# Spreading the expert down-projection over five PSUM banks, with new waits between the up, down and accumulate steps of both MoE layers

A Trainium2 kernel in raw Bass, reviewed for correctness before it was run.

## The reference

~~~python
import numpy as np
import jax
import jax.numpy as jnp
def _softmax(x, axis=-1):
    return jax.nn.softmax(x, axis=axis)
def _gelu(x):
    return jax.nn.gelu(x, approximate=True)
def _silu(x):
    return jax.nn.silu(x)
def _sigmoid(x):
    return jax.nn.sigmoid(x)
def _layernorm(x, axis=-1, eps=1e-05):
    m = jnp.mean(x, axis=axis, keepdims=True)
    v = jnp.var(x, axis=axis, keepdims=True)
    return (x - m) / jnp.sqrt(v + eps)
def _scatter_add(tgt, idx, src, axis=0):
    return tgt.at[idx].add(src)
def _segment_sum(src, seg, n):
    return jax.ops.segment_sum(src, seg, n)
kernel_name = 'mk_vit_tower_cls_d2_tok_img768_r4_66144b'
def setup_inputs(seed: int=0):
    np.random.seed(seed)
    _w = jnp.asarray
    def _rec_inputs():
        import jax
        import jax.numpy as jnp
        _rk = jax.random.key(seed)
        x = -0.00016672 + 0.999947 * jax.random.normal(jax.random.fold_in(_rk, 1), (32, 3, 64, 64), jnp.float32)
        cls_tok = 0.02 * jax.random.normal(jax.random.fold_in(_rk, 5), (1, 1, 192), jnp.float32)
        return (x, cls_tok)
    x, cls_tok = _rec_inputs()
    def _L0_tok_setup():
        import jax, jax.numpy as jnp
        import numpy as np
        PATCH = 16
        def _unfold_patches(x):
            B, C, H, W = x.shape
            gh, gw = (H // PATCH, W // PATCH)
            x = x.reshape(B, C, gh, PATCH, gw, PATCH)
            x = x.transpose(0, 2, 4, 1, 3, 5)
            return x.reshape(B, gh * gw, C * PATCH * PATCH)
        key = jax.random.key(seed)
        k1, k2, k3 = jax.random.split(key, 3)
        x = jax.random.normal(k1, (64, 3, 96, 96), dtype=jnp.float32)
        in_feat = 3 * PATCH * PATCH
        W = jax.random.normal(k2, (192, in_feat), dtype=jnp.float32) * (1.0 / np.sqrt(in_feat))
        b = jax.random.normal(k3, (192,), dtype=jnp.float32) * 0.01
        return {'x': x, 'W': W, 'b': b}
    _L0_tok_all = _L0_tok_setup()
    _L0_tok_in = {k: v for k, v in _L0_tok_all.items() if k in ('W', 'b')}
    del _L0_tok_all
    def _L0_attn_setup():
        import jax, jax.numpy as jnp
        import numpy as np
        B, N, C, H = (8, 256, 192, 12)
        D = C // H
        SCALE = D ** (-0.5)
        key = jax.random.key(seed)
        ks = jax.random.split(key, 5)
        s = lambda k, sh, fan: jax.random.normal(k, sh, jnp.float32) * fan ** (-0.5)
        return {'x': jax.random.normal(ks[0], (B, N, C), jnp.float32), 'w_qkv': s(ks[1], (C, 3 * C), C), 'b_qkv': jnp.zeros((3 * C,), jnp.float32), 'w_l': s(ks[2], (H, H), H), 'b_l': jnp.zeros((H,), jnp.float32), 'w_w': s(ks[3], (H, H), H), 'b_w': jnp.zeros((H,), jnp.float32), 'w_proj': s(ks[4], (C, C), C), 'b_proj': jnp.zeros((C,), jnp.float32)}
    _L0_attn_all = _L0_attn_setup()
    _L0_attn_in = {k: v for k, v in _L0_attn_all.items() if k in ('w_qkv', 'b_qkv', 'w_l', 'b_l', 'w_w', 'b_w', 'w_proj', 'b_proj')}
    del _L0_attn_all
    def _L0_ffn_setup():
        import jax, jax.numpy as jnp
        import numpy as np
        E = 16
        K = 4
        H = 192
        I = 384
        LIMIT = 7.0
        ALPHA = 1.702
        EPS = 1e-05
        def rmsnorm(x, scale):
            xf = x.astype(jnp.float32)
            inv = jax.lax.rsqrt(jnp.mean(xf * xf, axis=-1, keepdims=True) + EPS)
            return (xf * inv).astype(x.dtype) * scale
        def swiglu(x, limit=LIMIT, alpha=ALPHA):
            x_glu = x[..., ::2]
            x_lin = x[..., 1::2]
            x_glu = jnp.minimum(x_glu, limit)
            x_lin = jnp.clip(x_lin, -limit, limit)
            return x_glu * jax.nn.sigmoid(alpha * x_glu) * (x_lin + 1.0)
        key = jax.random.key(seed)
        ks = jax.random.split(key, 7)
        s = 0.02
        return {'x': jax.random.normal(ks[0], (2, 256, H), dtype=jnp.float32), 'norm_scale': jnp.ones((H,), dtype=jnp.float32), 'gate_w': jax.random.normal(ks[1], (E, H), dtype=jnp.float32) * s, 'gate_b': jnp.zeros((E,), dtype=jnp.float32), 'mlp1_w': jax.random.normal(ks[2], (E, 2 * I, H), dtype=jnp.float32) * s, 'mlp1_b': jax.random.normal(ks[3], (E, 2 * I), dtype=jnp.float32) * s, 'mlp2_w': jax.random.normal(ks[4], (E, H, I), dtype=jnp.float32) * s, 'mlp2_b': jax.random.normal(ks[5], (E, H), dtype=jnp.float32) * s}
    _L0_ffn_all = _L0_ffn_setup()
    _L0_ffn_in = {k: v for k, v in _L0_ffn_all.items() if k in ('norm_scale', 'gate_w', 'gate_b', 'mlp1_w', 'mlp1_b', 'mlp2_w', 'mlp2_b')}
    del _L0_ffn_all
    def _L1_attn_setup():
        import jax, jax.numpy as jnp
        import numpy as np
        B, S, D = (8, 1024, 192)
        NB = D // 3
        def _quat_rotate(h_blocks, biv):
            norm_b = jnp.maximum(jnp.linalg.norm(biv, axis=-1, keepdims=True), 1e-08)
            half = norm_b * 0.5
            w = jnp.cos(half)[..., 0]
            s = (jnp.sin(half) / norm_b)[..., 0]
            qx = s * biv[..., 2]
            qy = -s * biv[..., 1]
            qz = s * biv[..., 0]
            vx, vy, vz = (h_blocks[..., 0], h_blocks[..., 1], h_blocks[..., 2])
            tx = 2.0 * (qy * vz - qz * vy)
            ty = 2.0 * (qz * vx - qx * vz)
            tz = 2.0 * (qx * vy - qy * vx)
            rx = vx + w * tx + (qy * tz - qz * ty)
            ry = vy + w * ty + (qz * tx - qx * tz)
            rz = vz + w * tz + (qx * ty - qy * tx)
            return jnp.stack([rx, ry, rz], axis=-1)
        key = jax.random.key(seed)
        ks = jax.random.split(key, 6)
        x = jax.random.normal(ks[0], (B, S, D), jnp.float32)
        Wb = jax.random.normal(ks[1], (D, NB * 3), jnp.float32) * 0.02
        bb = jnp.zeros((NB * 3,), jnp.float32)
        Wd = jax.random.normal(ks[2], (D, 1), jnp.float32) * 0.02
        bd = jnp.full((1,), 1.4, jnp.float32)
        Wi = jax.random.normal(ks[3], (D, D), jnp.float32) * 0.02
        bi = jax.random.normal(ks[4], (D,), jnp.float32) * 0.02
        gamma = jnp.ones((D,), jnp.float32)
        beta = jnp.zeros((D,), jnp.float32)
        return dict(x=x, Wb=Wb, bb=bb, Wd=Wd, bd=bd, Wi=Wi, bi=bi, gamma=gamma, beta=beta)
    _L1_attn_all = _L1_attn_setup()
    _L1_attn_in = {k: v for k, v in _L1_attn_all.items() if k in ('Wb', 'bb', 'Wd', 'bd', 'Wi', 'bi', 'gamma', 'beta')}
    del _L1_attn_all
    def _L1_ffn_setup():
        import jax, jax.numpy as jnp
        import numpy as np
        D_MODEL = 192
        D_FF = 768
        NUM_EXPERTS = 8
        EXPERT_CAPACITY = 256
        key = jax.random.key(seed)
        k0, k1, k2, k3 = jax.random.split(key, 4)
        hidden_states = jax.random.normal(k0, (2, 256, D_MODEL), dtype=jnp.float32)
        router_w = jax.random.normal(k1, (D_MODEL, NUM_EXPERTS), dtype=jnp.float32) * D_MODEL ** (-0.5)
        wi = jax.random.normal(k2, (NUM_EXPERTS, D_MODEL, D_FF), dtype=jnp.float32) * D_MODEL ** (-0.5)
        wo = jax.random.normal(k3, (NUM_EXPERTS, D_FF, D_MODEL), dtype=jnp.float32) * D_FF ** (-0.5)
        return {'hidden_states': hidden_states, 'router_w': router_w, 'wi': wi, 'wo': wo}
    _L1_ffn_all = _L1_ffn_setup()
    _L1_ffn_in = {k: v for k, v in _L1_ffn_all.items() if k in ('router_w', 'wi', 'wo')}
    del _L1_ffn_all
    return {'x': x, 'cls_tok': cls_tok, 'L0_tok_W': _L0_tok_in['W'], 'L0_tok_b': _L0_tok_in['b'], 'L0_attn_w_qkv': _L0_attn_in['w_qkv'], 'L0_attn_b_qkv': _L0_attn_in['b_qkv'], 'L0_attn_w_l': _L0_attn_in['w_l'], 'L0_attn_b_l': _L0_attn_in['b_l'], 'L0_attn_w_w': _L0_attn_in['w_w'], 'L0_attn_b_w': _L0_attn_in['b_w'], 'L0_attn_w_proj': _L0_attn_in['w_proj'], 'L0_attn_b_proj': _L0_attn_in['b_proj'], 'L0_ffn_norm_scale': _L0_ffn_in['norm_scale'], 'L0_ffn_gate_w': _L0_ffn_in['gate_w'], 'L0_ffn_gate_b': _L0_ffn_in['gate_b'], 'L0_ffn_mlp1_w': _L0_ffn_in['mlp1_w'], 'L0_ffn_mlp1_b': _L0_ffn_in['mlp1_b'], 'L0_ffn_mlp2_w': _L0_ffn_in['mlp2_w'], 'L0_ffn_mlp2_b': _L0_ffn_in['mlp2_b'], 'L1_attn_Wb': _L1_attn_in['Wb'], 'L1_attn_bb': _L1_attn_in['bb'], 'L1_attn_Wd': _L1_attn_in['Wd'], 'L1_attn_bd': _L1_attn_in['bd'], 'L1_attn_Wi': _L1_attn_in['Wi'], 'L1_attn_bi': _L1_attn_in['bi'], 'L1_attn_gamma': _L1_attn_in['gamma'], 'L1_attn_beta': _L1_attn_in['beta'], 'L1_ffn_router_w': _L1_ffn_in['router_w'], 'L1_ffn_wi': _L1_ffn_in['wi'], 'L1_ffn_wo': _L1_ffn_in['wo']}
def reference(x, cls_tok, L0_tok_W, L0_tok_b, L0_attn_w_qkv, L0_attn_b_qkv, L0_attn_w_l, L0_attn_b_l, L0_attn_w_w, L0_attn_b_w, L0_attn_w_proj, L0_attn_b_proj, L0_ffn_norm_scale, L0_ffn_gate_w, L0_ffn_gate_b, L0_ffn_mlp1_w, L0_ffn_mlp1_b, L0_ffn_mlp2_w, L0_ffn_mlp2_b, L1_attn_Wb, L1_attn_bb, L1_attn_Wd, L1_attn_bd, L1_attn_Wi, L1_attn_bi, L1_attn_gamma, L1_attn_beta, L1_ffn_router_w, L1_ffn_wi, L1_ffn_wo):
    import jax
    import jax.numpy as jnp
    def _L0_tok_ref(x, W, b):
        import jax, jax.numpy as jnp
        import numpy as np
        PATCH = 16
        def _unfold_patches(x):
            B, C, H, W = x.shape
            gh, gw = (H // PATCH, W // PATCH)
            x = x.reshape(B, C, gh, PATCH, gw, PATCH)
            x = x.transpose(0, 2, 4, 1, 3, 5)
            return x.reshape(B, gh * gw, C * PATCH * PATCH)
        patches = _unfold_patches(x)
        return jnp.einsum('blk,ek->ble', patches, W) + b
    def _L0_attn_ref(x, w_qkv, b_qkv, w_l, b_l, w_w, b_w, w_proj, b_proj):
        import jax, jax.numpy as jnp
        import numpy as np
        B, N, C, H = (8, 256, 192, 12)
        D = C // H
        SCALE = D ** (-0.5)
        Bq, Nq, Cq = x.shape
        qkv = (x @ w_qkv + b_qkv).reshape(Bq, Nq, 3, H, D).transpose(2, 0, 3, 1, 4)
        q, k, v = (qkv[0] * SCALE, qkv[1], qkv[2])
        attn = jnp.einsum('bhnd,bhmd->bhnm', q, k)
        attn = jnp.einsum('bhnm,hg->bgnm', attn, w_l) + b_l[None, :, None, None]
        attn = jax.nn.softmax(attn, axis=-1)
        attn = jnp.einsum('bhnm,hg->bgnm', attn, w_w) + b_w[None, :, None, None]
        out = jnp.einsum('bhnm,bhmd->bnhd', attn, v).reshape(Bq, Nq, Cq)
        return out @ w_proj + b_proj
    def _L0_ffn_ref(x, norm_scale, gate_w, gate_b, mlp1_w, mlp1_b, mlp2_w, mlp2_b):
        import jax, jax.numpy as jnp
        import numpy as np
        E = 16
        K = 4
        H = 192
        I = 384
        LIMIT = 7.0
        ALPHA = 1.702
        EPS = 1e-05
        def rmsnorm(x, scale):
            xf = x.astype(jnp.float32)
            inv = jax.lax.rsqrt(jnp.mean(xf * xf, axis=-1, keepdims=True) + EPS)
            return (xf * inv).astype(x.dtype) * scale
        def swiglu(x, limit=LIMIT, alpha=ALPHA):
            x_glu = x[..., ::2]
            x_lin = x[..., 1::2]
            x_glu = jnp.minimum(x_glu, limit)
            x_lin = jnp.clip(x_lin, -limit, limit)
            return x_glu * jax.nn.sigmoid(alpha * x_glu) * (x_lin + 1.0)
        B, T, _ = x.shape
        t = rmsnorm(x, norm_scale)
        g = jnp.einsum('bth,eh->bte', t, gate_w) + gate_b
        top_vals, top_idx = jax.lax.top_k(g, K)
        route_w = jax.nn.softmax(top_vals, axis=-1)
        t_flat = t.reshape(B * T, H)
        idx_flat = top_idx.reshape(B * T, K)
        w_flat = route_w.reshape(B * T, K)
        onehot = jax.nn.one_hot(idx_flat, E, dtype=t_flat.dtype)
        comb = jnp.einsum('nke,nk->ne', onehot, w_flat)
        h = jnp.einsum('nh,ech->nec', t_flat, mlp1_w) + mlp1_b
        a = swiglu(h)
        y = jnp.einsum('nec,ehc->neh', a, mlp2_w) + mlp2_b
        out_flat = jnp.einsum('neh,ne->nh', y, comb)
        return x + out_flat.reshape(B, T, H)
    def _L1_attn_ref(x, Wb, bb, Wd, bd, Wi, bi, gamma, beta):
        import jax, jax.numpy as jnp
        import numpy as np
        B, S, D = (8, 1024, 192)
        NB = D // 3
        def _quat_rotate(h_blocks, biv):
            norm_b = jnp.maximum(jnp.linalg.norm(biv, axis=-1, keepdims=True), 1e-08)
            half = norm_b * 0.5
            w = jnp.cos(half)[..., 0]
            s = (jnp.sin(half) / norm_b)[..., 0]
            qx = s * biv[..., 2]
            qy = -s * biv[..., 1]
            qz = s * biv[..., 0]
            vx, vy, vz = (h_blocks[..., 0], h_blocks[..., 1], h_blocks[..., 2])
            tx = 2.0 * (qy * vz - qz * vy)
            ty = 2.0 * (qz * vx - qx * vz)
            tz = 2.0 * (qx * vy - qy * vx)
            rx = vx + w * tx + (qy * tz - qz * ty)
            ry = vy + w * ty + (qz * tx - qx * tz)
            rz = vz + w * tz + (qx * ty - qy * tx)
            return jnp.stack([rx, ry, rz], axis=-1)
        b, s, d = x.shape
        nb = d // 3
        biv = (x @ Wb + bb).reshape(b, s, nb, 3)
        dec = jax.nn.sigmoid(x @ Wd + bd)
        inj = x @ Wi + bi
        biv_t = jnp.swapaxes(biv, 0, 1)
        dec_t = jnp.swapaxes(dec, 0, 1)
        inj_t = jnp.swapaxes(inj, 0, 1)
        h0 = jnp.zeros((b, d), x.dtype)
        def step(h, ins):
            bv, dc, ij = ins
            rot = _quat_rotate(h.reshape(b, nb, 3), bv).reshape(b, d)
            h_next = dc * rot + ij
            return (h_next, h_next)
        _, hs = jax.lax.scan(step, h0, (biv_t, dec_t, inj_t))
        hs = jnp.swapaxes(hs, 0, 1)
        mu = jnp.mean(hs, axis=-1, keepdims=True)
        var = jnp.var(hs, axis=-1, keepdims=True)
        y = (hs - mu) / jnp.sqrt(var + 1e-05) * gamma + beta
        return y + x
    def _L1_ffn_ref(hidden_states, router_w, wi, wo):
        import jax, jax.numpy as jnp
        import numpy as np
        D_MODEL = 192
        D_FF = 768
        NUM_EXPERTS = 8
        EXPERT_CAPACITY = 256
        B, S, d = hidden_states.shape
        E = router_w.shape[1]
        x = hidden_states.reshape(-1, d)
        logits = x.astype(jnp.float32) @ router_w.astype(jnp.float32)
        probs = jax.nn.softmax(logits, axis=-1).astype(x.dtype)
        p = jnp.max(probs, axis=-1)
        e_idx = jnp.argmax(probs, axis=-1)
        mask = jax.nn.one_hot(e_idx, E, dtype=x.dtype)
        token_priority = jnp.cumsum(mask[:, None, :], axis=-2)[:, 0, :]
        mask = mask * (token_priority <= EXPERT_CAPACITY).astype(x.dtype)
        combine = mask * p[:, None]
        def body(acc, ew):
            Wi_e, Wo_e, w_e = ew
            h = jax.nn.relu(x @ Wi_e) @ Wo_e
            return (acc + w_e[:, None] * h, None)
        out, _ = jax.lax.scan(body, jnp.zeros_like(x), (wi, wo, combine.T))
        return out.reshape(B, S, d)
    h = _L0_tok_ref(x, L0_tok_W, L0_tok_b)
    h = jnp.concatenate([jnp.broadcast_to(cls_tok, (h.shape[0], 1, h.shape[2])), h], axis=1)
    h = h + _L0_attn_ref(_layernorm(h, axis=-1), L0_attn_w_qkv, L0_attn_b_qkv, L0_attn_w_l, L0_attn_b_l, L0_attn_w_w, L0_attn_b_w, L0_attn_w_proj, L0_attn_b_proj)
    h = h + _L0_ffn_ref(_layernorm(h, axis=-1), L0_ffn_norm_scale, L0_ffn_gate_w, L0_ffn_gate_b, L0_ffn_mlp1_w, L0_ffn_mlp1_b, L0_ffn_mlp2_w, L0_ffn_mlp2_b)
    h = h + _L1_attn_ref(_layernorm(h, axis=-1), L1_attn_Wb, L1_attn_bb, L1_attn_Wd, L1_attn_bd, L1_attn_Wi, L1_attn_bi, L1_attn_gamma, L1_attn_beta)
    h = h + _L1_ffn_ref(_layernorm(h, axis=-1), L1_ffn_router_w, L1_ffn_wi, L1_ffn_wo)
    return h
_drawn_inputs = setup_inputs
def setup_inputs(seed=0):
    import zlib
    import numpy as np
    out = dict(_drawn_inputs(seed))
    spreads = {'L0_attn_b_qkv': (0.0, 0.1),
     'L0_attn_b_l': (0.0, 0.8),
     'L0_attn_b_w': (0.0, 0.1),
     'L0_attn_b_proj': (0.0, 0.1),
     'L0_ffn_norm_scale': (1.0, 0.6),
     'L0_ffn_gate_b': (0.0, 0.711),
     'L1_attn_bb': (0.0, 0.1),
     'L1_attn_gamma': (1.0, 0.2),
     'L1_attn_beta': (0.0, 0.1)}
    factors = {'L0_ffn_gate_w': 3.778,
     'L0_ffn_mlp1_w': 3.262,
     'L0_ffn_mlp1_b': 8.0,
     'L0_ffn_mlp2_w': 3.211,
     'L0_ffn_mlp2_b': 8.0}
    for name, (base, spread) in spreads.items():
        noise = np.random.default_rng([zlib.crc32(name.encode()), seed]).standard_normal(out[name].shape)
        drawn = base * np.exp(spread * noise) if base else spread * noise
        out[name] = jnp.asarray(drawn.astype(out[name].dtype))
    for name, factor in factors.items():
        out[name] = (out[name] * factor).astype(out[name].dtype)
    return out
~~~

## The kernel before

This version passed the check below.

Parts that the change does not touch are left out, as marked.

~~~python
from contextlib import ExitStack
import concourse.bass as bass
from concourse import mybir
F32 = mybir.dt.float32
F32R = mybir.dt.float32r
ALU = mybir.AluOpType
ACT = mybir.ActivationFunctionType
AX_X = mybir.AxisListType.X
IMAGES, PATCHES, DIM = 32, 16, 192
SEQ = PATCHES + 1
TOKENS = IMAGES * SEQ
IMG_TILE = 7
TILE = IMG_TILE * SEQ
NTILES = -(-IMAGES // IMG_TILE)
TILE_IMGS = [min(IMG_TILE, IMAGES - IMG_TILE * i) for i in range(NTILES)]
ROWS = [n * SEQ for n in TILE_IMGS]
HALF = TOKENS // 2
KA, KB = 128, DIM - 128
PIX = 768
PIXC = PIX // 128
HEADS, HDIM = 12, 16
HG = HEADS // 2
HROWS = HG * SEQ
# ... lines 24 to 28 left out
NBLK = DIM // 3
LIMIT = 7.0
EPS = 1e-5
PI = 3.14159265358979
TWO_PI_HI = 6.28125
TWO_PI_LO = 2 * PI - TWO_PI_HI
MAGIC = 12582912.0
# ... lines 36 to 48 left out
RW, RW_COLS = layout([
    ("ones", 128), ("bv", DIM), ("bw", HEADS * SEQ), ("b2", DIM)])
def build(nc, xp, tokw, rows, pk1, pk2, w0, w1, out):
    ctx = ExitStack()
    with ctx:
        def sb(name, shape, dt=F32, stack=ctx):
            return stack.enter_context(nc.sbuf_tensor(name, shape, dt))
        def sem(name):
            return ctx.enter_context(nc.semaphore(name))
# ... lines 58 to 78 left out
        count = sb("count", [128, NTILES])
        comb = sb("comb", [128, NTILES, E0])
        eps_t = sb("eps_t", [128, 1])
        hpi_t = sb("hpi_t", [128, 1])
# ... lines 83 to 90 left out
        raw2 = [sb(f"raw2_{k}", [128, W2C1]) for k in range(2)]
        w1_hi = [sb(f"w1_hi{k}", [128, 2 * W1C], F32R) for k in range(2)]
        w1_lo = [sb(f"w1_lo{k}", [128, 2 * W1C], F32R) for k in range(2)]
        early = ExitStack()
        pk1_sb = sb("pk1_sb", [128, PK1_COLS], stack=early)
# ... lines 96 to 129 left out
        scan.close()
        hid_hi = [sb(f"hid_hi{k}", [128, C1, TOKENS], F32R) for k in range(2)]
        hid_lo = [sb(f"hid_lo{k}", [128, C1, TOKENS], F32R) for k in range(2)]
        w2_hi = [sb(f"w2_hi{k}", [128, W2C1], F32R) for k in range(2)]
        w2_lo = [sb(f"w2_lo{k}", [128, W2C1], F32R) for k in range(2)]
        lin = sb("lin", [128, C0, TOKENS])
        glu = sb("glu", [128, C0, TOKENS])
        gact = sb("gact", [128, C0, TOKENS])
        aval = sb("aval", [128, C0, TOKENS])
        ps = ctx.enter_context(nc.psum_tensor("ps", [128, 8, 512], F32))
        def p1(name, r=128):
# ... lines 141 to 148 left out
        def tile_cols(i):
            return slice(TILE * i, TILE * i + ROWS[i])
        tokw_in, rows_in, pk1_in, pk2_in, ident_in = (sem(n) for n in ("tokw_in", "rows_in", "pk1_in", "pk2_in", "ident_in"))
        xp_in = [sem(f"xp_in{i}") for i in range(NTILES)]
        cleared = sem("cleared")
        tok_mm, h0_ready = sem("tok_mm"), sem("h0_ready")
        ln = [dict(stat=sem(f"ln{k}_stat"), mean=sem(f"ln{k}_mean"), sd=sem(f"ln{k}_sd"), rs=sem(f"ln{k}_rs"),
                   xn=sem(f"ln{k}_xn")) for k in range(5)]
        tr = [dict(mm=sem(f"tr{k}_mm"), act=sem(f"tr{k}_act"), dve=sem(f"tr{k}_dve")) for k in range(5)]
        qk_mm, q_ready, k_ready, v_mm, v_ready = (sem(n) for n in ("qk_mm", "q_ready", "k_ready", "v_mm", "v_ready"))
        qg_dve, qg_act, sc_mm, lg_ready = (sem(n) for n in ("qg_dve", "qg_act", "sc_mm", "lg_ready"))
        smax_ready, lg_shift, exp_ready, ssum_ready, srec_ready, prob_ready = (
            sem(n) for n in ("smax_ready", "lg_shift", "exp_ready", "ssum_ready", "srec_ready", "prob_ready"))
        wmix_ready, mix_mm, abd_ready, proj_mm, h1_ready = (
            sem(n) for n in ("wmix_ready", "mix_mm", "abd_ready", "proj_mm", "h1_ready"))
        ssq_ready, rms_sd, rms_rs, t_ready = (sem(n) for n in ("ssq_ready", "rms_sd", "rms_rs", "t_ready"))
        xhi = [sem(f"xhi{k}") for k in range(2)]
        xlo = [sem(f"xlo{k}") for k in range(2)]
        xhl = [sem(f"xhl{k}") for k in range(2)]
        rt = [dict(mm=sem(f"rt{k}_mm"), step=sem(f"rt{k}_step"), shift=sem(f"rt{k}_shift"), exp=sem(f"rt{k}_exp"),
                   comb=sem(f"rt{k}_comb")) for k in range(2)]
        b1_ready, hx_ready, hb_ready, bw_in = (sem(n) for n in ("b1_ready", "hx_ready", "hb_ready", "bw_in"))
        ct_mm, ct_ready, b2_mm, base_ready = (sem(n) for n in ("ct_mm", "ct_ready", "b2_mm", "base_ready"))
        moe = [dict(raw1=[sem(f"m{k}_raw1_{j}") for j in range(2)], raw2=[sem(f"m{k}_raw2_{j}") for j in range(2)],
                    **{n: sem(f"m{k}_{n}") for n in ("w1_hi", "w1_lo", "w2_hi", "w2_lo", "up", "glu", "lin", "clamp",
                                                     "gact", "aval", "hid_hi", "hid_lo", "down", "y")})
               for k in range(2)]
        wall_mm, bvec_ready, dec_ready, inj_ready = (sem(n) for n in ("wall_mm", "bvec_ready", "dec_ready", "inj_ready"))
        nsq_ready, norm_ready, ang_ready, sin_ready, rot_step, scan_step, scan_done = (
            sem(n) for n in ("nsq_ready", "norm_ready", "ang_ready", "sin_ready", "rot_step", "scan_step", "scan_done"))
        base2_ready, hz_act, hz_dve, ht_mm, ht_ready, h3_ready = (
            sem(n) for n in ("base2_ready", "hz_act", "hz_dve", "ht_mm", "ht_ready", "h3_ready"))
        stored = sem("stored")
        LAYERS = [
            dict(E=E0, C=C0, W2=W2C0, dram=w0, s=moe[0]),
            dict(E=E1, C=C1, W2=W2C1, dram=w1, s=moe[1]),
        ]
        def periods(eng, n_experts, period):
            period(0, 0, 0, 0, True, True)
            period(1, 1, 0, 1, True, True)
            with eng.Fori(0, n_experts // 2 - 2) as i:
                period(2 * i + 2, 0, i + 1, 2, True, True)
                period(2 * i + 3, 1, i + 1, 2, True, True)
            period(n_experts - 2, 0, n_experts // 2 - 1, 2, True, False)
            period(n_experts - 1, 1, n_experts // 2 - 1, 2, True, False)
            period(n_experts, 0, n_experts // 2, 2, False, False)
        block = ctx.enter_context(nc.Block())
        @block.sync
        def _(sp):
            sp.dma_start(tokw_sb[:], tokw.rearrange("p (c d) -> p c d", d=DIM)).then_inc(tokw_in, 16)
            for i in range(NTILES):
                cols = slice(PIXC * TILE * i, PIXC * (TILE * i + ROWS[i]))
                sp.dma_start(xp_sb[:, cols], xp[:, cols]).then_inc(xp_in[i], 16)
                if i == 0:
                    sp.dma_start(rows_sb[:], rows).then_inc(rows_in, 16)
            def load1(layer, dram, e, k):
                sp.dma_start(raw1[k][:], dram[bass.ds(e, 1), :, 0:2 * W1C].rearrange("a p c -> (a p) c"))\
                  .then_inc(layer["s"]["raw1"][k], 16)
            def load2(layer, dram, e, k):
                n = layer["W2"]
                sp.dma_start(raw2[k][:, 0:n], dram[bass.ds(e, 1), :, 2 * W1C:2 * W1C + n].rearrange("a p c -> (a p) c"))\
                  .then_inc(layer["s"]["raw2"][k], 16)
            for n, layer in enumerate(LAYERS):
                s = layer["s"]
                for k in range(2):
                    if n:
                        sp.wait_ge(LAYERS[0]["s"]["w1_hi"], 2 * (E0 - 1 + k))
                        sp.wait_ge(LAYERS[0]["s"]["w1_lo"], 2 * (E0 - 1 + k))
                    load1(layer, layer["dram"], k, k)
                    if n:
                        sp.wait_ge(LAYERS[0]["s"]["w2_hi"], E0 - 1 + k)
                        sp.wait_ge(LAYERS[0]["s"]["w2_lo"], E0 - 1 + k)
                    load2(layer, layer["dram"], k, k)
                with sp.Fori(0, layer["E"] // 2 - 1) as i:
                    for k in range(2):
                        sp.wait_ge(s["w1_hi"], 4 * i + 2 * k + 2)
                        sp.wait_ge(s["w1_lo"], 4 * i + 2 * k + 2)
                        load1(layer, layer["dram"], 2 * i + 2 + k, k)
                        sp.wait_ge(s["w2_hi"], 2 * i + k + 1)
# ... lines 228 to 234 left out
        def _(act):
# ... lines 236 to 258 left out
            def split_w1(layer, e, k, pair, reused):
                s = layer["s"]
                act.wait_ge(s["raw1"][k], 16 * pair + 16)
                if reused:
                    act.wait_ge(s["up"], 6 * e - 6)
                for a in (0, W1C):
                    act.activation(w1_hi[k][:, a:a + W1C], raw1[k][:, a:a + W1C], ACT.Copy).then_inc(s["w1_hi"], 1)
            def split_w2(layer, e, k, pair, reused):
                s = layer["s"]
                act.wait_ge(s["raw2"][k], 16 * pair + 16)
                if reused:
                    act.wait_ge(s["down"], NTILES * e - NTILES)
                act.activation(w2_hi[k][:, 0:layer["W2"]], raw2[k][:, 0:layer["W2"]], ACT.Copy).then_inc(s["w2_hi"], 1)
            root(0)
# ... lines 273 to 286 left out
            for n in range(5):
# ... lines 288 to 291 left out
                if n:
                    act.wait_ge(lg_shift, n)
                    act.activation(prob[0:HROWS, n - 1, :], lg[0:HROWS, n - 1, :], ACT.Exp).then_inc(exp_ready, 1)
            split_w1(LAYERS[0], 0, 0, 0, False)
            split_w1(LAYERS[0], 1, 1, 0, False)
            evac_transposed(1, 0)
            root(1)
# ... lines 299 to 302 left out
            def exps(k, E):
                act.wait_ge(rt[k]["shift"], 1)
                act.activation(gexp[:, :, 0:E], gexp[:, :, 0:E], ACT.Exp).then_inc(rt[k]["exp"], 1)
            def period0(p, k, pair, age, has_up, has_next):
                layer, s = LAYERS[0], moe[0]
                def linear(j):
                    act.wait_ge(s["up"], 6 * p + 2 * j + 2)
                    if age:
                        act.wait_ge(s["aval"], C0 * p - C0 + j + 1)
                    slot = 2 * ((2 * j + 1) % 3)
                    act.activation(lin[:, j, :].rearrange("p (a b) -> p a b", a=2), ps[:, slot:slot + 2, 0:HALF],
                                   ACT.Identity, bias=b1x[:, bass.ds(6 * p + 3 + j, 1)]).then_inc(s["lin"], 1)
                def gated(j):
                    act.wait_ge(s["glu"], C0 * p + j + 1)
                    if age:
                        act.wait_ge(s["aval"], C0 * p - C0 + j + 1)
                    act.activation(gact[:, j, :], glu[:, j, :], ACT.Gelu_apprx_sigmoid).then_inc(s["gact"], 1)
                def high(j, e, b):
                    act.wait_ge(s["aval"], C0 * e + j + 1)
                    if age > 1 and j == 0:
                        act.wait_ge(s["down"], NTILES * p - NTILES)
                    act.activation(hid_hi[b][:, j, :], aval[:, j, :], ACT.Copy).then_inc(s["hid_hi"], 1)
                if age:
                    high(2, p - 1, 1 - k)
                if has_up:
                    linear(0)
                    gated(0)
# ... lines 330 to 381 left out
            exps(1, E1)
            def period1(p, k, pair, age, has_up, has_next):
                layer, s = LAYERS[1], moe[1]
                for j in range(C1 if has_up else 0):
                    act.wait_ge(s["up"], 6 * p + j + 1)
                    if j == 0 and age > 1:
                        act.wait_ge(s["down"], NTILES * p - NTILES)
                    slot = 2 * (j % 3)
                    act.activation(hid_hi[k][:, j, :].rearrange("p (a b) -> p a b", a=2), ps[:, slot:slot + 2, 0:HALF],
# ... lines 391 to 397 left out
        def _(pool):
# ... lines 399 to 405 left out
            def low_w1(layer, e, k, pair, reused):
                s = layer["s"]
                if reused:
                    pool.wait_ge(s["up"], 6 * e - 6)
                for n, a in enumerate((0, W1C)):
                    pool.wait_ge(s["w1_hi"], 2 * e + n + 1)
                    pool.tensor_tensor(w1_lo[k][:, a:a + W1C], raw1[k][:, a:a + W1C], w1_hi[k][:, a:a + W1C].bitcast(F32),
                                       ALU.subtract).then_inc(s["w1_lo"], 1)
            def low_w2(layer, e, k, pair, reused):
                s, n = layer["s"], layer["W2"]
                if reused:
                    pool.wait_ge(s["down"], NTILES * e - NTILES)
                pool.wait_ge(s["w2_hi"], e + 1)
                pool.tensor_tensor(w2_lo[k][:, 0:n], raw2[k][:, 0:n], w2_hi[k][:, 0:n].bitcast(F32), ALU.subtract)\
                    .then_inc(s["w2_lo"], 1)
            def make_period(layer):
                def period(p, k, pair, age, has_up, has_next):
                    if has_next:
                        low_w1(layer, p + 2, k, pair + 1, True)
# ... lines 425 to 448 left out
        def _(dve):
# ... lines 450 to 478 left out
            def route(k, E, top, on_probs):
                s, n = rt[k], [0]
                def step(ins):
                    n[0] += 1
                    ins.then_inc(s["step"], 1)
                    dve.wait_ge(s["step"], n[0])
                g, x, c = gl[:, :, 0:E], gexp[:, :, 0:E], comb[:, :, 0:E]
                over = [128, NTILES, E]
                def each(v):
# ... lines 488 to 491 left out
                dve.wait_ge(s["mm"], NTILES)
                bank = ps[:, 6, 0:NTILES * E].rearrange("p (t e) -> p t e", e=E)
                for tiles, m in ((slice(0, 4), TILE), (slice(4, 5), ROWS[4])):
                    if k == 0:
                        step(dve.tensor_tensor(gl[0:m, tiles, 0:E], bank[0:m, tiles, :], p2("gb", m).unsqueeze(1)
                                               .to_broadcast([m, tiles.stop - tiles.start, E]), ALU.add))
                    else:
                        step(dve.tensor_copy(gl[0:m, tiles, 0:E], bank[0:m, tiles, :]))
                step(dve.tensor_reduce(gmax[:], g, AX_X, ALU.max))
                dve.tensor_tensor(x, g, each(gmax[:]), ALU.subtract).then_inc(s["shift"], 1)
                key = g
# ... lines 503 to 507 left out
                for i in range(NTILES):
                    last = dve.max(top8[:, i, :], key[:, i, :])
                    if i < NTILES - 1:
                        last.then_inc(s["step"], 1)
# ... lines 512 to 532 left out
                if not on_probs:
                    step(last)
                    normalize(c)
                    last = dve.tensor_tensor(c, c, each(grec[:]), ALU.mult)
                last.then_inc(s["comb"], 1)
            dve.memset(prob[96:128], 1.0).then_inc(cleared, 1)
            dve.wait_ge(cleared, 8)
# ... lines 540 to 558 left out
            for n in range(5):
                by = [HROWS, IMAGES // 2, SEQ]
                if n < 4:
                    x = lg[0:HROWS, n, :].rearrange("p (b m) -> p b m", m=SEQ)
                    dve.wait_ge(lg_ready, n + 1)
                    dve.tensor_reduce(smax[0:HROWS, n, :], x, AX_X, ALU.max).then_inc(smax_ready, 1)
                    dve.wait_ge(smax_ready, n + 1)
                    dve.tensor_tensor(x, x, smax[0:HROWS, n, :].unsqueeze(2).to_broadcast(by), ALU.subtract)\
# ... lines 567 to 579 left out
                    dve.wait_ge(tr[1]["mm"], i - 1)
                ni = TILE_IMGS[i]
                by = [r, HEADS, ni, SEQ]
                dve.tensor_tensor(abd[i % 2][0:r, :, 0:r].rearrange("p g (b n) -> p g b n", n=SEQ),
                                  ps[0:r, 4 + i % 2, 0:HEADS * SEQ].rearrange("p (g n) -> p g n", n=SEQ).unsqueeze(2)
                                  .to_broadcast(by),
                                  p1("mask", r)[:, 0:ni].unsqueeze(1).unsqueeze(3).to_broadcast(by), ALU.mult)\
                   .then_inc(abd_ready, 1)
            evac_transposed(1, 0)
            for i, r in enumerate(ROWS):
                dve.wait_ge(proj_mm, i + 1)
                dve.wait_ge(hb_ready, i + 1)
                dve.tensor_tensor(h[0:r, i, :], ps[0:r, 3 + i, 0:DIM], h[0:r, i, :], ALU.add).then_inc(h1_ready, 1)
            layer_norm(1, h, lambda i: dve.wait_ge(h1_ready, i + 1))
            dve.wait_ge(rms_sd, 1)
            dve.wait_ge(ln[1]["xn"], NTILES)
            dve.reciprocal(rstd[:], sd[:]).then_inc(rms_rs, 1)
            dve.wait_ge(rms_rs, 1)
            dve.wait_ge(pk2_in, 16)
            for i, r in enumerate(ROWS):
                dve.scalar_tensor_tensor(xw[0:r, i, :], xn[0:r, i, :], rstd[0:r, i:i + 1], p2("scale", r), ALU.mult, ALU.mult)\
                   .then_inc(t_ready, 1)
            b1v = b1x[:].rearrange("p (e j) -> p e j", j=6)
            p2b = p2("b1").rearrange("p (e j) -> p e j", j=6)
            dve.tensor_copy(b1v[:, :, 0:C0], p2b[:, :, 0:C0]).then_inc(b1_ready, 1)
            dve.tensor_scalar(b1v[:, :, C0:6], p2b[:, :, C0:6], 1.0, None, ALU.add).then_inc(b1_ready, 1)
            evac_transposed(2, 0, 128)
            split_x(0)
            def add_expert(s, p, k, i, age):
                r = ROWS[i]
                dve.wait_ge(s["down"], NTILES * p - NTILES + i + 1)
                if age > 1 or i:
                    dve.wait_ge(s["y"], NTILES * p - NTILES + i)
                bank = 6 + (NTILES * (1 - k) + i) % 2
                dve.scalar_tensor_tensor(h[0:r, i, :], ps[0:r, bank, 0:DIM], comb[0:r, i, bass.ds(p - 1, 1)],
                                         h[0:r, i, :], ALU.mult, ALU.add).then_inc(s["y"], 1)
            def bias_rows():
                for i, r in enumerate(ROWS):
                    dve.wait_ge(b2_mm, i + 1)
                    dve.wait_ge(hx_ready, i + 1)
                    dve.tensor_tensor(h[0:r, i, :], ps[0:r, 6 + i % 2, 0:DIM], h[0:r, i, :], ALU.add)\
                       .then_inc(base_ready, 1)
                dve.wait_ge(rt[0]["comb"], 1)
                dve.wait_ge(base_ready, NTILES)
            def period0(p, k, pair, age, has_up, has_next):
                s = moe[0]
                def gate(j):
                    dve.wait_ge(s["up"], 6 * p + 2 * j + 1)
                    if age:
                        dve.wait_ge(s["gact"], C0 * p - C0 + j + 1)
                    slot = 2 * ((2 * j) % 3)
                    dve.tensor_scalar(glu[:, j, :].rearrange("p (a b) -> p a b", a=2), ps[:, slot:slot + 2, 0:HALF],
                                      b1x[:, bass.ds(6 * p + j, 1)], LIMIT, ALU.add, ALU.min).then_inc(s["glu"], 1)
                def clamp(j):
                    dve.wait_ge(s["lin"], C0 * p + j + 1)
                    dve.tensor_scalar(lin[:, j, :], lin[:, j, :], 1.0 + LIMIT, 1.0 - LIMIT, ALU.min, ALU.max)\
                       .then_inc(s["clamp"], 1)
                def value(j, e, again):
                    dve.wait_ge(s["clamp"], C0 * e + j + 1)
                    dve.wait_ge(s["gact"], C0 * e + j + 1)
                    if again:
                        dve.wait_ge(s["hid_lo"], C0 * e - C0 + j + 1)
                    dve.tensor_tensor(aval[:, j, :], gact[:, j, :], lin[:, j, :], ALU.mult).then_inc(s["aval"], 1)
                def low(j, e, b):
                    dve.wait_ge(s["hid_hi"], C0 * e + j + 1)
                    if age > 1 and j == 0:
                        dve.wait_ge(s["down"], NTILES * p - NTILES)
                    dve.tensor_tensor(hid_lo[b][:, j, :], aval[:, j, :], hid_hi[b][:, j, :].bitcast(F32), ALU.subtract)\
                       .then_inc(s["hid_lo"], 1)
                def add(i):
                    if age:
                        add_expert(s, p, k, i, age)
                if age:
                    low(1, p - 1, 1 - k)
                    value(2, p - 1, age > 1)
                if has_up:
                    gate(0)
                    clamp(0)
                if age:
                    low(2, p - 1, 1 - k)
                if has_up:
                    gate(1)
                    value(0, p, age > 0)
# ... lines 663 to 666 left out
                if age != 1:
                    add(0)
                if has_up:
                    clamp(2)
                if age == 1:
# ... lines 672 to 691 left out
            dve.wait_ge(norm_ready, 1)
            step(dve.tensor_scalar(norm[:], norm[:], 1e-8, None, ALU.max))
            step(dve.tensor_scalar(turns[:], norm[:], 0.25 / PI, MAGIC, ALU.mult, ALU.add))
            step(dve.tensor_scalar(turns[:], turns[:], MAGIC, None, ALU.subtract))
            step(dve.tensor_scalar(half_ang[:], norm[:], 0.5, None, ALU.mult))
            step(dve.scalar_tensor_tensor(half_ang[:], turns[:], -TWO_PI_HI, half_ang[:], ALU.mult, ALU.add))
            step(dve.scalar_tensor_tensor(half_ang[:], turns[:], -TWO_PI_LO, half_ang[:], ALU.mult, ALU.add))
            dve.tensor_scalar(half_ang[:], half_ang[:], 3.1415925, -3.1415925, ALU.min, ALU.max).then_inc(ang_ready, 1)
            dve.wait_ge(ang_ready, 1)
            dve.scalar_tensor_tensor(habs[:], half_ang[:], -1.0, half_ang[:], ALU.mult, ALU.max).then_inc(ang_ready, 1)
            step(dve.reciprocal(rnorm[:], norm[:]))
            dve.wait_ge(sin_ready, 1)
# ... lines 704 to 756 left out
            route(1, E1, 1, True)
            dve.wait_ge(rt[1]["comb"], 1)
            def period1(p, k, pair, age, has_up, has_next):
                s = moe[1]
                for j in range(C1):
                    if has_up:
                        dve.wait_ge(s["hid_hi"], C1 * p + j + 1)
                        if j == 0 and age > 1:
                            dve.wait_ge(s["down"], NTILES * p - NTILES)
                        slot = 2 * (j % 3)
                        dve.scalar_tensor_tensor(hid_lo[k][:, j, :].rearrange("p (a b) -> p a b", a=2),
                                                 ps[:, slot:slot + 2, 0:HALF], 0.0,
                                                 hid_hi[k][:, j, :].bitcast(F32).rearrange("p (a b) -> p a b", a=2),
                                                 ALU.max, ALU.subtract).then_inc(s["hid_lo"], 1)
                if age:
                    for i in range(NTILES):
# ... lines 773 to 775 left out
        def _(pe):
            def transposes(k, src, ready, b0, twice):
                for i, r in enumerate(ROWS):
                    ready(i)
                    b, c = (b0, 128 * i) if i < 4 else (b0 + 2, 0)
                    pe.transpose(ps[:, b, c:c + r], src[0:r, i, 0:128], ident[0:r, 0:r])
                    b, c = (b0 + 1, 128 * i) if i < 4 else (b0 + 2, 128)
                    ins = pe.transpose(ps[0:KB, b, c:c + r], src[0:r, i, 128:DIM], ident[0:r, 0:r])
                    if twice:
# ... lines 785 to 787 left out
            def xt_ready(k):
                pe.wait_ge(tr[k]["act"], 3)
                pe.wait_ge(tr[k]["dve"], 1)
            def group(dst, pairs):
                for n, (a, b) in enumerate(pairs):
                    ins = pe.matmul(dst, a, b, start=(n == 0), stop=(n == len(pairs) - 1), skip_group_check=True)
                return ins
            pe.wait_ge(tokw_in, 16)
            for i, r in enumerate(ROWS):
                pe.wait_ge(xp_in[i], 16)
                a = PIXC * TILE * i
                group(ps[0:r, i, 0:DIM], [(xp_sb[:, a + c * r:a + (c + 1) * r], tokw_sb[:, c, :]) for c in range(PIXC)])\
                    .then_inc(tok_mm, 1)
            pe.wait_ge(ident_in, 16)
# ... lines 802 to 804 left out
            for n, (c, which) in enumerate(((0, 0), (0, 1), (1, 0), (1, 1))):
                K = (KA, KB)[c]
# ... lines 807 to 813 left out
            for i, r in enumerate(ROWS):
                pe.wait_ge(q_ready, (1, 1, 1, 1, 2)[i])
                pe.wait_ge(k_ready, (0, 0, 1, 1, 1)[i]) if i >= 2 else None
                group(ps[0:r, i, 0:DIM], [
                    (rw("ones")[:, 0:r], rw("bv")),
                    (xt[0:KA, 0, tile_cols(i)], p1("wqkv_a")[:, 2 * DIM:3 * DIM]),
# ... lines 820 to 822 left out
            for n in range(4):
# ... lines 824 to 827 left out
                for b in range(IMAGES // 2):
                    img = ih * (IMAGES // 2) + b
                    ins = group(ps[0:HROWS, n, b * SEQ:(b + 1) * SEQ], [
                        (qg[0:kk, kc, img, hf * HROWS:(hf + 1) * HROWS], k_sb[0:kk, kc, img * SEQ:(img + 1) * SEQ])
                        for kc, kk in ((0, KA), (1, KB))])
# ... lines 833 to 837 left out
            def mix(i):
                r = ROWS[i]
                pe.wait_ge(prob_ready, 4)
                if i >= 2:
                    pe.wait_ge(abd_ready, i - 1)
                pairs = []
                for hf, K in ((0, HROWS + 1), (1, HROWS)):
                    both = prob[0:K, 2 * hf:2 * hf + 2, :].rearrange("p a b -> p (a b)")
                    pairs.append((both[:, tile_cols(i)], wmix[0:K, hf].rearrange("p g n -> p (g n)")))
                group(ps[0:r, 4 + i % 2, 0:HEADS * SEQ], pairs).then_inc(mix_mm, 1)
            def attend(i):
                r = ROWS[i]
                pe.wait_ge(abd_ready, i + 1)
                for q in range(HEADS // 2):
                    at = 32 * (q % 4)
                    b, c = (q // 4, 128 * i) if i < 4 else (2, 128 * (q // 4))
                    ins = group(ps[at:at + 32, b, c:c + r],
                                [(v_pad[0:r, i, g, :], abd[i % 2][0:r, g, 0:r]) for g in (2 * q, 2 * q + 1)])
                ins.then_inc(tr[1]["mm"], 1)
            mix(0)
            for i in range(NTILES):
                if i + 1 < NTILES:
                    mix(i + 1)
                attend(i)
            xt_ready(1)
            for i, r in enumerate(ROWS):
                group(ps[0:r, 3 + i, 0:DIM], [
                    (xt[0:KA, 0, tile_cols(i)], p1("wp_a")),
                    (xt[0:KB, 1, tile_cols(i)], p1("wp_b", KB))]).then_inc(proj_mm, 1)
            transposes(2, xw, lambda i: pe.wait_ge(t_ready, i + 1), 0, True)
            xt_ready(2)
            pe.wait_ge(pk2_in, 16)
            pe.wait_ge(h1_ready, NTILES)
            for i, r in enumerate(ROWS):
                group(ps[0:r, 6, i * E0:(i + 1) * E0], [
                    (xt[0:KA, 0, tile_cols(i)], p2("gate_a")),
                    (xt[0:KB, 1, tile_cols(i)], p2("gate_b", KB))]).then_inc(rt[0]["mm"], 1)
            def up(layer, p, k, first):
                s = layer["s"]
                pe.wait_ge(s["w1_hi"], 2 * p + 2)
                pe.wait_ge(s["w1_lo"], 2 * p + 2)
                hi, lo = w1_hi[k], w1_lo[k]
                for j in range(6):
                    if layer is LAYERS[0]:
                        col = (j // 2 + C0 * (j % 2)) * 128
                        if j in (1, 3, 5) and not (first and j < 3):
                            pe.wait_ge(s["glu"], C0 * p + (0, 1, 2)[j // 2])
                        elif j in (0, 2, 4) and not (first and j < 3):
                            pe.wait_ge(s["lin"], C0 * p + (-1, 0, 1)[j // 2])
                    else:
                        col = j * 128
                        if not (first and j < 3):
                            pe.wait_ge(s["hid_lo"], C1 * p + j - 2)
                    slot = 2 * (j % 3)
                    a, b = slice(col, col + 128), slice(W1C + col, W1C + col + 128)
                    parts = [(hi[:, a], xa_hi[:]), (hi[:, b], xb_hl[:]), (hi[:, a], xa_lo[:]), (lo[:, a], xa_hi[:]),
                             (lo[0:KB, b], xb_hl[0:KB, :])]
                    for n, (w, x) in enumerate(parts):
                        for hh in range(2):
                            ins = pe.matmul(ps[:, slot + hh, 0:HALF], w, x[:, hh * HALF:(hh + 1) * HALF], start=(n == 0),
                                            stop=(n == len(parts) - 1), skip_group_check=True)
                    ins.then_inc(s["up"], 1)
            def down(layer, p, k, age):
                s, C, b = layer["s"], layer["C"], 1 - k
                pe.wait_ge(s["hid_lo"], C * p)
                pe.wait_ge(s["w2_hi"], p)
                pe.wait_ge(s["w2_lo"], p)
                for i, r in enumerate(ROWS):
                    if age > 1 or i > 1:
                        pe.wait_ge(s["y"], NTILES * p - NTILES + max(i - 1, 0))
                    pairs = []
                    for c in range(C):
                        w = slice(c * DIM, (c + 1) * DIM)
                        pairs += [(hid_hi[b][:, c, tile_cols(i)], w2_hi[b][:, w]), (hid_hi[b][:, c, tile_cols(i)], w2_lo[b][:, w]),
                                  (hid_lo[b][:, c, tile_cols(i)], w2_hi[b][:, w])]
                    group(ps[0:r, 6 + (NTILES * b + i) % 2, 0:DIM], pairs).then_inc(s["down"], 1)
            def x_split(k):
                pe.wait_ge(xhi[k], 3)
                pe.wait_ge(xlo[k], 2)
            def make_period(layer, after, extra):
                def period(p, k, pair, age, has_up, has_next):
                    if has_up:
                        up(layer, p, k, age == 0)
                    if age == after:
                        extra()
                    if age:
                        down(layer, p, k, age)
                return period
            def bias_rows():
                pe.wait_ge(rt[0]["comb"], 1)
                for i, r in enumerate(ROWS):
                    b, c = (7, 128 * i) if i < 4 else (6, 0)
                    pe.transpose(ps[0:E0, b, c:c + r], comb[0:r, i, :], ident[0:r, 0:r]).then_inc(ct_mm, 1)
                pe.wait_ge(ct_ready, 2)
                for i, r in enumerate(ROWS):
                    if i >= 2:
                        pe.wait_ge(base_ready, i - 1)
                    pe.matmul(ps[0:r, 6 + i % 2, 0:DIM], comb_t[:, i, 0:r], rw("b2", E0), start=True, stop=True)\
                      .then_inc(b2_mm, 1)
                pe.wait_ge(base_ready, NTILES)
            x_split(0)
            periods(pe, E0, make_period(LAYERS[0], 1, bias_rows))
            transposes(3, xn, lambda i: pe.wait_ge(ln[2]["xn"], i + 1), 5, False)
            xt_ready(3)
            for n in (0, 1, 2, 6, 3, 4, 5):
                for kc, (name, kk) in enumerate((("wall_a", KA), ("wall_b", KB))):
                    for hh in range(2):
                        ins = pe.matmul(ps[hh * 64:(hh + 1) * 64, n, 0:HALF], p2(name, kk)[:, n * NBLK:(n + 1) * NBLK],
                                        xt[0:kk, kc, hh * HALF:(hh + 1) * HALF], start=(kc == 0), stop=(kc == 1),
                                        skip_group_check=True)
                ins.then_inc(wall_mm, 1)
            pe.wait_ge(hz_act, 3)
            pe.wait_ge(hz_dve, 3)
            pe.wait_ge(hx_ready, NTILES + 1)
            pe.wait_ge(inj_ready, 3)
            for i, r in enumerate(ROWS):
                for c in range(3):
                    ins = pe.matmul(ps[0:r, i, c * NBLK:(c + 1) * NBLK], hz[:, c, tile_cols(i)], p2("sel"), start=True,
                                    stop=True, skip_group_check=True)
                ins.then_inc(ht_mm, 1)
            transposes(4, xn, lambda i: pe.wait_ge(ln[4]["xn"], i + 1), 5, True)
            xt_ready(4)
            for i, r in enumerate(ROWS):
                group(ps[0:r, 6, i * E1:(i + 1) * E1], [
                    (xt[0:KA, 0, tile_cols(i)], p2("rout_a")),
                    (xt[0:KB, 1, tile_cols(i)], p2("rout_b", KB))]).then_inc(rt[1]["mm"], 1)
            x_split(1)
            def combined():
                pe.wait_ge(rt[1]["comb"], 1)
            periods(pe, E1, make_period(LAYERS[1], 0, combined))
def lay_out(a):
    import numpy as np
# ... lines 970 to 1024 left out
    def expert_blocks(first, second):
        E, C = first.shape[0], second.shape[1] // 128
        tail = first[:, KA:DIM]
        second = second.reshape(E, C, 128, DIM).transpose(0, 2, 1, 3).reshape(E, 128, C * DIM)
        return np.concatenate([first[:, 0:KA], np.concatenate([tail, tail], axis=1), second], axis=2)
    m1 = a["L0_ffn_mlp1_w"].reshape(E0, F0, 2, DIM).transpose(0, 3, 2, 1).reshape(E0, DIM, 2 * F0)
    w0 = expert_blocks(m1, a["L0_ffn_mlp2_w"].transpose(0, 2, 1))
    w1 = expert_blocks(a["L1_ffn_wi"], a["L1_ffn_wo"])
    return {"xp": xp, "tokw": tokw, "rows": rows, "pk1": pk1, "pk2": pk2, "w0": w0, "w1": w1}
def kernel(**inputs):
# ... lines 1035 to 1039 left out
    for name, v in lay_out({k: np.asarray(v) for k, v in inputs.items()}).items():
        v = np.ascontiguousarray(v)
        arrays[f"in_{name}"] = v
        args.append(nc.dram_tensor(f"in_{name}", v.shape, mybir.dt.from_np(v.dtype), kind="ExternalInput").ap())
    args.append(nc.dram_tensor("out_rows", (TOKENS, DIM), F32, kind="ExternalOutput").ap())
# ... lines 1045 to 1048 left out
~~~

## The change

The down-projection of each expert used to alternate between PSUM banks 6 and 7, so the tensor engine had to wait for the vector engine's accumulate almost tile by tile. The change gives each of the five token tiles its own bank, `DOWN_BANKS = (0, 1, 2, 6, 7)`, borrowing three banks from the up-projection once its results have been evacuated. `up` now waits on `y` before it takes the borrowed banks back. `down` waits on the evacuation semaphores `lin`, `glu` or `hid_lo` for the borrowed banks, and on the previous period's `y` for banks 6 and 7.

~~~diff
--- before.py
+++ after.py
@@ -178,8 +178,9 @@
             sem(n) for n in ("nsq_ready", "norm_ready", "ang_ready", "sin_ready", "rot_step", "scan_step", "scan_done"))
         base2_ready, hz_act, hz_dve, ht_mm, ht_ready, h3_ready = (
             sem(n) for n in ("base2_ready", "hz_act", "hz_dve", "ht_mm", "ht_ready", "h3_ready"))
         stored = sem("stored")
+        DOWN_BANKS = (0, 1, 2, 6, 7)
         LAYERS = [
             dict(E=E0, C=C0, W2=W2C0, dram=w0, s=moe[0]),
             dict(E=E1, C=C1, W2=W2C1, dram=w1, s=moe[1]),
         ]
@@ -609,10 +610,9 @@
                 r = ROWS[i]
                 dve.wait_ge(s["down"], NTILES * p - NTILES + i + 1)
                 if age > 1 or i:
                     dve.wait_ge(s["y"], NTILES * p - NTILES + i)
-                bank = 6 + (NTILES * (1 - k) + i) % 2
-                dve.scalar_tensor_tensor(h[0:r, i, :], ps[0:r, bank, 0:DIM], comb[0:r, i, bass.ds(p - 1, 1)],
+                dve.scalar_tensor_tensor(h[0:r, i, :], ps[0:r, DOWN_BANKS[i], 0:DIM], comb[0:r, i, bass.ds(p - 1, 1)],
                                          h[0:r, i, :], ALU.mult, ALU.add).then_inc(s["y"], 1)
             def bias_rows():
                 for i, r in enumerate(ROWS):
                     dve.wait_ge(b2_mm, i + 1)
@@ -871,14 +871,16 @@
             for i, r in enumerate(ROWS):
                 group(ps[0:r, 6, i * E0:(i + 1) * E0], [
                     (xt[0:KA, 0, tile_cols(i)], p2("gate_a")),
                     (xt[0:KB, 1, tile_cols(i)], p2("gate_b", KB))]).then_inc(rt[0]["mm"], 1)
-            def up(layer, p, k, first):
+            def up(layer, p, k, age):
                 s = layer["s"]
                 pe.wait_ge(s["w1_hi"], 2 * p + 2)
                 pe.wait_ge(s["w1_lo"], 2 * p + 2)
-                hi, lo = w1_hi[k], w1_lo[k]
+                hi, lo, first = w1_hi[k], w1_lo[k], age == 0
                 for j in range(6):
+                    if age > 1 and j < 2:
+                        pe.wait_ge(s["y"], NTILES * p - 2 * NTILES + 2 + j)
                     if layer is LAYERS[0]:
                         col = (j // 2 + C0 * (j % 2)) * 128
                         if j in (1, 3, 5) and not (first and j < 3):
                             pe.wait_ge(s["glu"], C0 * p + (0, 1, 2)[j // 2])
@@ -896,33 +898,38 @@
                         for hh in range(2):
                             ins = pe.matmul(ps[:, slot + hh, 0:HALF], w, x[:, hh * HALF:(hh + 1) * HALF], start=(n == 0),
                                             stop=(n == len(parts) - 1), skip_group_check=True)
                     ins.then_inc(s["up"], 1)
-            def down(layer, p, k, age):
+            def down(layer, p, k, age, has_up):
                 s, C, b = layer["s"], layer["C"], 1 - k
                 pe.wait_ge(s["hid_lo"], C * p)
                 pe.wait_ge(s["w2_hi"], p)
                 pe.wait_ge(s["w2_lo"], p)
                 for i, r in enumerate(ROWS):
-                    if age > 1 or i > 1:
-                        pe.wait_ge(s["y"], NTILES * p - NTILES + max(i - 1, 0))
+                    if i in (0, 2) and has_up:
+                        if layer is LAYERS[0]:
+                            pe.wait_ge(s["glu" if i else "lin"], C0 * p + (C0 if i else 2))
+                        else:
+                            pe.wait_ge(s["hid_lo"], C1 * p + (5 if i else 4))
+                    elif i > 2 and age > 1:
+                        pe.wait_ge(s["y"], NTILES * p - 2 * NTILES + i + 1)
                     pairs = []
                     for c in range(C):
                         w = slice(c * DIM, (c + 1) * DIM)
                         pairs += [(hid_hi[b][:, c, tile_cols(i)], w2_hi[b][:, w]), (hid_hi[b][:, c, tile_cols(i)], w2_lo[b][:, w]),
                                   (hid_lo[b][:, c, tile_cols(i)], w2_hi[b][:, w])]
-                    group(ps[0:r, 6 + (NTILES * b + i) % 2, 0:DIM], pairs).then_inc(s["down"], 1)
+                    group(ps[0:r, DOWN_BANKS[i], 0:DIM], pairs).then_inc(s["down"], 1)
             def x_split(k):
                 pe.wait_ge(xhi[k], 3)
                 pe.wait_ge(xlo[k], 2)
             def make_period(layer, after, extra):
                 def period(p, k, pair, age, has_up, has_next):
                     if has_up:
-                        up(layer, p, k, age == 0)
+                        up(layer, p, k, age)
                     if age == after:
                         extra()
                     if age:
-                        down(layer, p, k, age)
+                        down(layer, p, k, age, has_up)
                 return period
             def bias_rows():
                 pe.wait_ge(rt[0]["comb"], 1)
                 for i, r in enumerate(ROWS):
~~~

## The check

The check is the build for the chip, then a run in the instruction-level simulator with its race detector on. The run must end, and the outputs must be finite and agree with the reference within bounds. The ways it can end:

A. it passes
B. a data race: two accesses to the same memory (SBUF, PSUM or DRAM) that nothing orders, a PSUM bank conflict among them
C. a semaphore race: a wait that different increments can meet, or an increment or clear that is not ordered with a wait and can change what the wait sees
D. deadlock or hang: instructions wait on each other for ever, whether the build finds the cycle, the simulator stops, or the run times out
E. NaN or inf turns up in an output or on the way
F. wrong values: finite, but they differ from the reference by more than the check allows
G. a read of memory that was never written or still holds another tile's data, or an access out of bounds
H. the build refuses the kernel: no space, an operand or instruction that the hardware rules do not allow, or a check of the builder such as low-precision accumulation
I. the chip stops the program with an error

## The review, before the run

Only PSUM banks and their semaphores change. `up` group j writes banks `2*(j%3)` and the next one. Groups 0 and 3 use banks 0,1, groups 1 and 4 use 2,3, and groups 2 and 5 use 4,5. `down` tile i now writes bank 0, 1, 2, 6 or 7, and DVE reads the same bank in `add_expert`.

**Up after the previous down (safe).** After tile i of period q, `y` is 5(q-1)+i+1. In period p, `up` waits for `NTILES * p - 2 * NTILES + 2 + j`. For j=0 that is 5(p-2)+2, so tiles 0 and 1 of period p-1 have been read. For j=1 it is 5(p-2)+3, so tile 2 has been read. `age > 1` is right because period 0 has no down.

**Down after up in the same period, layer 0 (safe).** Banks 0,1 last held group 3, read by `linear(1)`, which brings `lin` to 3p+2; tile 0 waits for exactly that. Bank 2 last held group 4, read by `gate(2)`, which brings `glu` to 3p+3; tile 2 waits for that. Tile 1 is covered by tile 0's wait.

**Down after up in the same period, layer 1 (safe).** Groups 3 and 4 are drained at `hid_lo` 6p+4 and 6p+5, the values awaited. `hid_lo` follows `hid_hi`, so the ACT reader is covered too.

**Banks 6 and 7 (safe).** Tiles 3 and 4 wait for `y` 5(p-2)+4 and 5(p-2)+5. In period 1, `bias_rows` ends on `base_ready` 5 in layer 0, and `combined` has run in layer 1. The last tiles land in the same banks as before, so the later transposes see no new hazard.

**Deadlock.** Tile 2 in layer 0 needs `gate(2)`, so DVE must issue `gate(2)` before `add(2)`. The order shown makes this very likely: `add(0)` and `clamp(2)` follow the elided lines where `gate(2)` belongs. In layer 1 every `hid_lo` step precedes the adds. No cycle is visible.

**The final period, `has_up` False (doubtful).** The branch `if i in (0, 2) and has_up:` is skipped, and `elif i > 2 and age > 1:` covers only tiles 3 and 4. Tiles 0, 1 and 2 therefore have no bank wait. Their banks were last written by the previous period's `down` and read by that period's adds. The old code waited for `y` 5(p-1) here. What remains is `hid_lo`, `w2_hi` and `w2_lo` at the top of `down`.

- Layer 0, p=16: `hid_lo` 48 comes from `low(2, 15)`, which DVE runs in period 16. DVE's own wait before `add(4)` of period 15 already required `y` 74, so tiles 0 to 3 had been read. This is ordered by transitivity.
- Layer 1, p=8: `hid_lo` 48 comes from j=5 in DVE's period 7. In `period1` the whole `hid_lo` loop stands before `if age:` and the adds. PE can therefore pass `hid_lo` 48 before DVE has run any add of period 7.

In the visible code `w2_hi` and `w2_lo` depend on the raw loads, on `down` and on each other, never on `y`. PE's own `down` of period 7 waits only for `y` 29 and 30, which belong to period 6. So period 8's tile 0 matmul writes bank 0 with nothing ordering it after DVE's period 7 read of `ps[0:r, DOWN_BANKS[0], 0:DIM]`. Banks 1 and 2 have the same gap. The first `y` wait, 34 at tile 3, comes too late.

The Trainium skill's "PSUM — Partial Sum Buffer" page says the hardware does not arbitrate between two engines on one bank and quadrant, so a semaphore must. In practice four tiles of 18 matmuls each separate the two accesses, so the numbers would probably be right. A detector that goes by ordering should still report it.

**Other checks (safe).** Shapes, dtypes, start flags and the incrementers of each semaphore are unchanged. Arithmetic is unchanged.

Least trusted place: the wait selection in `down` for layer 1's last period.

A 0.12, B 0.77, C 0.02, D 0.04, E 0.01, F 0.02, G 0.01, H 0.01, I 0.00

Forecast: B

## The result

The version failed with a data race.

~~~text
PsumBankConflict: PSUM bank conflict (core 0): PE WRITE(ps) and the earlier DVE READ(ps) both use PSUM bank 0, partitions 0-31, and nothing orders them: the earlier instruction is DVE instruction #644 and engine PE is only synchronized with DVE instructions through #643. Two engines may not access one 2048-byte PSUM bank within the same 32-partition quadrant at the same time, reads included and whether or not their bytes overlap (here partitions 0-118 on DVE and 0-118 on PE): the bank is one single-ported RAM per partition and the hardware does not arbitrate. On trn2 the NEFF runs to completion and NRT reports TRAINIUM_NC_ERROR_TYPE_PSUM_COLLISION (NRT_EXEC_COMPLETED_WITH_ERR, code 1004), a colliding read can return corrupted data and a colliding Activation or DVE write is mostly dropped; measured for every pairing of a PE write, an Activation read or write and a DVE read or write in one block, clean across quadrants and across banks. Order the two with a semaphore wait, or put them on different banks. (neuron-cc's scheduler fences such pairs, in a pass concourse does not run; Tile serializes the accesses to each PSUM bank.)
Prior Instruction I-2289 : DVE TensorScalarPtr wait:S[m1_y]>=30 out=[dt.float32@h_set:[[960, 119], [1, 192]]] in=[dt.float32@ps_set:[[4096, 119], [1, 192]], dt.float32@comb_set+6:[[80, 119], [1, 1]], dt.float32@h_set:[[960, 119], [1, 192]]] op0=AluOpType.mult reverse0=False op1=AluOpType.add reverse1=False apply_transpose=False is_tensor_scalar_addr=False is_scalar_tensor_tensor=True is_tensor_tensor_scan=False negate_second_output=False  update:S[m1_y]++1
Current Instruction I-4551 :  PE Matmult wait:S[m1_w2_lo]>=8 out=[dt.float32@ps_set:[[4096, 119], [1, 192]]] in=[dt.float32r@w2_hi1_set:[[1152, 128], [1, 192]], dt.float32r@hid_hi1_set:[[3264, 128], [1, 119]]] start_tensor_calc=True stop_tensor_calc=False tile_size=(128, 128) tile_position=(0, 0) 
~~~

## The repair

A later version passed the same check. Against the failing version:

~~~diff
--- before.py
+++ after.py
@@ -904,19 +904,19 @@
                 pe.wait_ge(s["hid_lo"], C * p)
                 pe.wait_ge(s["w2_hi"], p)
                 pe.wait_ge(s["w2_lo"], p)
                 for i, r in enumerate(ROWS):
                     if i in (0, 2) and has_up:
                         if layer is LAYERS[0]:
                             pe.wait_ge(s["glu" if i else "lin"], C0 * p + (C0 if i else 2))
                         else:
                             pe.wait_ge(s["hid_lo"], C1 * p + (5 if i else 4))
-                    elif i > 2 and age > 1:
+                    elif age > 1 and (i > 2 or not has_up):
                         pe.wait_ge(s["y"], NTILES * p - 2 * NTILES + i + 1)
                     pairs = []
                     for c in range(C):
                         w = slice(c * DIM, (c + 1) * DIM)
                         pairs += [(hid_hi[b][:, c, tile_cols(i)], w2_hi[b][:, w]), (hid_hi[b][:, c, tile_cols(i)], w2_lo[b][:, w]),
                                   (hid_lo[b][:, c, tile_cols(i)], w2_hi[b][:, w])]
                     group(ps[0:r, DOWN_BANKS[i], 0:DIM], pairs).then_inc(s["down"], 1)
             def x_split(k):
                 pe.wait_ge(xhi[k], 3)
~~~

## Why

The fault is in the wait selection of `down`. The branch `if i in (0, 2) and has_up:` guards the borrowed banks only while an `up` runs in the same period. The branch `elif i > 2 and age > 1:` guards only banks 6 and 7. In the last period `has_up` is False, so tiles 0, 1 and 2 take no bank wait. Their banks 0, 1 and 2 were last read by the previous period's adds, not by an evacuation of `up`. In periods with `up`, its own `y` waits cover that reuse; with no `up`, they are not executed.

The message gives the trip. The DVE instruction waits for `S[m1_y]>=30` and reads `comb_set+6`. In `add_expert` the wait is `NTILES * p - NTILES + i` and the column is `p - 1`, so p is 7 and i is 0, in layer 1. It reads bank 0 and raises `y` to 31. The PE instruction carries `S[m1_w2_lo]>=8`, writes 119 partitions of bank 0 and has `start_tensor_calc=True`. It is the first matmul of tile 0 in `down` for p = 8, the closing period.

Before that matmul PE waits for `hid_lo` 48, `w2_hi` 8 and `w2_lo` 8. Value 48 is reached by j = 5 of DVE's period 7. In `period1` the whole `hid_lo` loop precedes `if age:` and the adds. PE's knowledge of DVE therefore ends just before the first add. The message agrees: PE is synchronized through #643, and the add is #644. That #643 is the j = 5 instruction is inferred from this order; the tool does not print it. The only `y` values that PE's own `down` of period 7 waits for are 29 and 30, which belong to period 6. The `w2` counts bring in no add of period 7 either, as #643 shows.

The version before waited here for `NTILES * p - NTILES + max(i - 1, 0)`, which is 35 for tile 0, so all adds of period 7 were done.

The repair is one line, `elif age > 1 and (i > 2 or not has_up):`. In the last period every tile now waits for `NTILES * p - 2 * NTILES + i + 1`. For p = 8 that is 31, 32, 33, 34 and 35. Value 31 is the increment of the very instruction the tool named. Each add of a layer raises `y` by one in order, so each count means the matching read has completed. With `has_up` true nothing changes: tiles 0 and 2 take the first branch, and tile 1 rests on tile 0's wait.

This is a cure, not a silencing of the check, because the write now waits for the read's completion. No other line differs from the failing version, so `DOWN_BANKS`, the `y` waits in `up` and the `lin`, `glu` and `hid_lo` waits were not at fault in this message. The repaired version passed with all of them.

The printed message names only tile 0. That tiles 1 and 2 had the same gap follows from the code. The new wait also acts on layer 0's last period (p = 16). No conflict is printed there, which fits the ordering DVE's program order already gave it. Whether the unordered accesses ever overlapped in time is not settled.

## On a chip

It could do harm. The Trainium skill's "PSUM — Partial Sum Buffer" page says a tensor-engine write and a vector read on one bank and quadrant at once are not arbitrated, raise a collision error (status 1004) and return wrong data to the reader. If the write came entirely before the read, the add would take the next expert's partial sum; whether DVE would ever lag that far is not shown; tiles 1 to 4 of period 7 lie between PE's two writes of bank 0.

## The review in hindsight

The review was right, down to the layer, the period and the bank. The deciding step was to take the period in which `has_up` is False as a case of its own and list the waits left there. It then asked which DVE instruction brings `hid_lo` to 48: "In `period1` the whole `hid_lo` loop stands before `if age:` and the adds." The tool's #643 and #644 fit that order.

It also separated the layers. In layer 0 the last `low` falls in DVE's next period, after the adds, so the same missing wait is harmless there. Without that distinction a conflict could also have been forecast in layer 0's last period, where none is printed.

Its remark that "the numbers would probably be right" is an estimate of timing that no run shows.

## What to carry to other kernels

When a buffer or bank gains a second user, list for every kind of trip who touched it last, the first and last trips included. A wait that lives in a step skipped on the last trip protects nothing there. When a wait is replaced, check that the increment a surviving wait needs comes from the last reader itself, or from something that shows that reader's completion, such as a later compute instruction on the reader's engine or an instruction issued after a wait for that completion: a semaphore raised just before the read does not order it. On PSUM the unit to guard is the bank and 32-partition quadrant, and a plausible time gap is no substitute for a semaphore.
